# A change to a kernel

A Trainium2 kernel in raw Bass. Each change is traced through the code before it is run; then its result is given, and at the end why.

## The inputs

From the reference program:

~~~python
kernel_name = 'mk_gnn_resnorm_d2_gnn_r8_1ce8ad'
~~~

The reference program's inputs, by name, type and shape:

~~~text
x: float32 [6250, 128]
src: int32 [100000]
dst: int32 [100000]
edge_attr_64: float32 [100000, 64]
edge_weight: float32 [100000]
L0_gnn_We1: float32 [64, 128]
L0_gnn_be1: float32 [128]
L0_gnn_We2: float32 [128, 128]
L0_gnn_be2: float32 [128]
L0_gnn_Wt: float32 [1, 128]
L0_gnn_bt: float32 [128]
L0_gnn_Wn1: float32 [256, 128]
L0_gnn_bn1: float32 [128]
L0_gnn_Wn2: float32 [128, 128]
L0_gnn_bn2: float32 [128]
L1_gnn_W_rel0: float32 [128, 128]
L1_gnn_b_rel0: float32 [128]
L1_gnn_W_root0: float32 [128, 128]
L1_gnn_W_rel1: float32 [128, 128]
L1_gnn_b_rel1: float32 [128]
L1_gnn_W_root1: float32 [128, 128]
~~~

## The kernel

This version passes the check below. Parts that the changes do not touch are left out, as marked.

~~~python
import concourse.bass as bass
from concourse import mybir
from contextlib import ExitStack
def gnn_program(nc, x, src, dst, edge_attr, edge_time, We1, be1, We2, be2, Wt, bt, Wn1, bn1, Wn2, bn2,
                Wr0, br0, Wo0, Wr1, br1, Wo1, out):
    f32, bf16, i32 = mybir.dt.float32, mybir.dt.bfloat16, mybir.dt.int32
    ALU, ACT, AX = mybir.AluOpType, mybir.ActivationFunctionType, mybir.AxisListType
    P = 128
    N, F = x.shape
    E, CH = edge_attr.shape
    NT = -(-N // P)
    NP = NT * P
    WN = P
    NWIN = NP // WN
    TPG = 4
    GE = TPG * P
    NG = -(-E // GE)
    LAST = E - GE
    REPEATED = NG * GE - E
    U = 4
    assert NG % U == 0 and F == P
    HALVES = 2
# ... lines 23 to 28 stand in the diff
    NOWHERE = float(1 << 20)
    NPH = 3
    table = [nc.dram_tensor(f"table{i}", (NP, F), f32, kind="Internal").ap() for i in range(NPH)]
    ctx = ExitStack()
    with ctx:
        def sb(name, shape, dt=f32):
            return ctx.enter_context(nc.sbuf_tensor(name, shape, dt))
        def bank(name):
            return ctx.enter_context(nc.psum_tensor(name, [P, 512], f32))
        def sem(name):
            return ctx.enter_context(nc.semaphore(name))
        we1, we2 = sb("we1", [CH, P]), sb("we2", [P, P])
        wn1, wn2 = sb("wn1", [P, 2, P]), sb("wn2", [P, P])
        wr = [sb("wr0", [P, P]), sb("wr1", [P, P])]
        wo = [sb("wo0", [P, P]), sb("wo1", [P, P])]
        cols = sb("cols", [P, 4])
        be1_c, be2_c, wt_c, bt_c = (cols[:, i:i + 1] for i in range(4))
        bias_rows = sb("bias_rows", [P, NPH, P])
        bn2_row = sb("bn2_row", [1, P])
        ident = sb("ident", [P, P])
        iota = sb("iota", [P, WN])
        win_base = sb("win_base", [P, NWIN])
        ones = sb("ones", [P, P])
# ... lines 52 to 57 stand in the diff
        base_row = sb("base_row", [1, HALVES * P], i32)
        flag = sb("flag", [1, 1], i32)
        prep = own[:, 0:4 * HALVES * TPG, :].rearrange("p t f -> p (t f)").rearrange("p (a h e) -> p a h e", a=4, h=HALVES)
        dst_i, src_i = prep[:, 0].bitcast(i32), prep[:, 1].bitcast(i32)
        dst_g, src_g = prep[:, 2], prep[:, 3]
        lo, hi, base, over = (sb(n, [P, HALVES]) for n in ("lo", "hi", "base", "over"))
        over1, over_f = sb("over1", [P, 1]), sb("over_f", [1, 1])
        diag = sb("diag", [P, HALVES, P])
        ea = sb("ea", [P, U, TPG, CH])
        tsb = sb("tsb", [P, U, GE])
        eaT, h1, tw, efT = sb("eaT", [CH, 2, GE]), sb("h1", [P, 2, GE]), sb("tw", [P, 2, GE]), sb("efT", [P, 2, GE])
        idx = sb("idx", [P, U, TPG], i32)
        rows = sb("rows", [P, U, TPG, F])
        msg = sb("msg", [P, 2, TPG, F])
        onehot = sb("onehot", [P, 2, TPG, WN])
# ... lines 73 to 79 stand in the diff
        B = [bank(f"bank{i}") for i in range(8)]
        ps_t, ps_h, ps_e, ps_z, ps_s, ps_d = B[:6]
        def pair(i):
            return [B[2 * i], B[2 * i + 1]]
        SPAN = [(0, 4), (4, CT)]
        def width(t):
            return (SPAN[t][1] - SPAN[t][0]) * P
        def in_fm(t):
            return slice(SPAN[t][0] * P, SPAN[t][1] * P)
# ... lines 89 to 95 stand in the diff
        ea_in = [sem(f"ea_in{u}") for u in range(U)]
        ts_in = [sem(f"ts_in{u}") for u in range(U)]
# ... lines 98 to 104 stand in the diff
                eng.wait_ge(semaphore, value)
        def wait_alone(eng, semaphore, value):
            wait(eng, semaphore, value)
            if not isinstance(value, int):
                eng.sem_inc(s["passed_" + str(eng.engine).split(".")[-1]], 1)
        def over_chunks(eng, step):
            for c in range(2):
                step(c, c, 0)
            with eng.Fori(1, NCH // 2) as i:
# ... lines 114 to 124 stand in the diff
            for k in range(2 * U):
                step(k, k % U, k)
            with eng.Fori(2, NG // U) as i:
                for u in range(U):
                    step(i * U + u, u, i)
            for k in range(NG, NG + lags):
# ... lines 131 to 136 stand in the diff
        block = ctx.enter_context(nc.Block())
        @block.sync
        def _(sp):
            cursor = [0]
            def one(dst_ap, src_ap, semaphore):
                sp.dma_start(dst_ap, src_ap).then_inc(semaphore, 16)
            def load_rows(semaphore, frm, c, u):
                if isinstance(c, int) and c == NCH - 1 and frm.shape[0] < NP:
                    sp.dma_start(xs[:, u, 0:CT - 1, :],
                                 frm[c * CN:c * CN + (CT - 1) * P, :].rearrange("(t p) f -> p t f", p=P)).then_inc(semaphore, 16)
                    sp.dma_start(xs[0:TAIL, u, CT - 1, :], frm[N - TAIL:N, :]).then_inc(semaphore, 16)
                else:
                    sp.dma_start(xs[:, u, :, :],
                                 frm[bass.ds(c * CN, CN), :].rearrange("(t p) f -> p t f", p=P)).then_inc(semaphore, 32)
            def store_rows(m, to, c, u):
                if isinstance(c, int) and c == NCH - 1 and to.shape[0] < NP:
                    sp.dma_start(to[c * CN:c * CN + (CT - 1) * P, :].rearrange("(t p) f -> p t f", p=P),
                                 done_rows[:, u, 0:CT - 1, :]).then_inc(stored[m][u], 16)
                    sp.dma_start(to[N - TAIL:N, :], done_rows[0:TAIL, u, CT - 1, :]).then_inc(stored[m][u], 16)
# ... lines 156 to 172 stand in the diff
                one(bias_rows[:, m, :], v.rearrange("(a n) -> a n", a=1).to_broadcast((P, P)), s["weights"])
            one(bn2_row[:, :], bn2.rearrange("(a n) -> a n", a=1), s["weights"])
            for i, v in enumerate((be1, be2, None, bt)):
                one(cols[:, i:i + 1], Wt.rearrange("a n -> n a") if v is None else v.rearrange("(n a) -> n a", a=1), s["weights"])
# ... lines 177 to 185 stand in the diff
                sp.dma_start(ea[:, u, :, :], edge_attr[bass.ds(first, GE), :].rearrange("(p j) c -> p j c", j=TPG)).then_inc(ea_in[u], 16)
                wait_alone(sp, s["sig_done"], g - U + 1)
                sp.dma_start(tsb[:, u, :], edge_time[bass.ds(first, GE)].rearrange("(a e) -> a e", a=1).to_broadcast((P, GE))).then_inc(ts_in[u], 16)
            for g in range(U):
                edges(g, g, g)
            with sp.Fori(1, NG // U - 1) as i:
                for u in range(U):
# ... lines 193 to 206 stand in the diff
                    wait(sp, proj[m]["rows"], c)
                    load_rows(proj[m]["in0"], table[m], c, 0)
                    if m == 2:
                        load_rows(proj[m]["in1"], table[1], c, 1)
                load_own(0)
# ... lines 212 to 218 stand in the diff
            sp.wait_ge(stored[NPH][1], 16 * (NCH // 2))
        @block.gpsimd
# ... lines 221 to 226 stand in the diff
                                    pattern=[[-1, P]], channel_multiplier=1).then_inc(s["consts"], 1)
            nc.gpsimd.memset(ones[:, :], 1.0).then_inc(s["consts"], 1)
            nc.gpsimd.memset(ones16[:, :], 1.0).then_inc(s["consts"], 1)
            nc.gpsimd.iota(iota[:, :], pattern=[[1, WN]], base=0, channel_multiplier=0,
                           allow_small_or_imprecise_dtypes=True).then_inc(s["consts"], 1)
# ... lines 232 to 238 stand in the diff
            nc.gpsimd.affine_select(out=dst_g[:, 1, :], in_=dst_g[:, 1, :], compare_op=ALU.is_ge, fill=NOWHERE,
                                    base=GE * 2 * q - REPEATED, pattern=[[1, GE]], channel_multiplier=-GE * 2).then_inc(s["masked"], 1)
            for ph in range(NPH):
                table_stored(pool, ph)
                def group(g, u, i, ph=ph):
                    pool.wait_ge(s["idx_ready"], ph * NG + g + 1)
                    if ph == 0:
                        wait_alone(pool, s["c_done"], g - U + 1)
                    elif not isinstance(g, int) or g >= U:
                        wait_alone(pool, s["seg_done"], ph * NG + g - U + 1)
                    for j in range(TPG):
                        nc.gpsimd.indirect_dma_start(
                            rows[:, u, j, :], None, table[ph][:, :],
                            bass.IndirectOffsetOnAxis(ap=idx[:, u, j:j + 1], axis=0)).then_inc(gathered[u], 16)
                for g in range(U):
                    group(g, g, 0)
                with pool.Fori(1, NG // U) as i:
# ... lines 256 to 258 left out
        def _(act):
            def stage_idx(ph, g, u, i):
                if not (isinstance(g, int) and g < U):
                    before = ph * (NG // U) + (g // U if isinstance(g, int) else i)
                    act.wait_ge(gathered[u], 16 * TPG * before)
                nc.scalar.copy(idx[:, u, :], src_idx[:, bass.ds(g * TPG, TPG)]).then_inc(s["idx_ready"], 1)
            def turn(m, c, u):
                act.wait_ge(proj[m]["turned"], c + 1)
                wait(act, proj[m]["product"], c - 1 if m == 0 else c)
# ... lines 268 to 276 stand in the diff
                if has(k, 1):
                    g = k - 1
                    act.wait_ge(s["m1_done"], g + 1)
                    wait(act, s["m2_done"], g - 1)
                    nc.scalar.activation(h1[:, (u - 1) % 2, :], ps_h[:, :], ACT.Relu, bias=be1_c).then_inc(s["h_done"], 1)
                if has(k, 2):
                    g = k - 2
                    v = (u - 2) % U
                    use = g // U + 1 if isinstance(g, int) else (i + 1 if u >= 2 else i)
                    act.wait_ge(ts_in[v], 16 * use)
                    wait(act, s["b_done"], g - 1)
                    nc.scalar.activation(tw[:, v % 2, :].rearrange("f (j p) -> f j p", j=TPG),
                                         tsb[:, v, :].rearrange("f (p j) -> f j p", j=TPG),
# ... lines 290 to 294 left out
                    nc.scalar.activation(m, m, ACT.Relu).then_inc(s["r_done"], 1)
            over_steps(act, step, 5)
            def deviations(n, c, v):
                act.wait_ge(node[n]["mv"], c + 1)
                nc.scalar.activation(std[:, v, :], mv[:, v, :, 1], ACT.Sqrt, bias=eps_c[:, :]).then_inc(node[n]["std"], 1)
# ... lines 300 to 325 stand in the diff
                    nc.scalar.copy(idx[:, g, :], src_idx[:, g * TPG:(g + 1) * TPG]).then_inc(s["idx_ready"], 1)
                for g in range(U, 2 * U):
                    stage_idx(ph, g, g - U, 1)
                def round_(i):
                    for u in range(U):
                        stage_idx(ph, (i + 1) * U + u, u, i + 1)
                    turn(ph, i - 1, 0)
                round_(1)
                with act.Fori(2, NCH + 1) as i:
# ... lines 335 to 338 left out
                def relu(c, u, i):
                    act.wait_ge(node[1]["added"], c + 1)
                    wait(act, stored[2][u], 16 * i)
                    nc.scalar.activation(done_rows[:, u, :, :], nm[:, u, :, :], ACT.Relu).then_inc(node[1]["rows"], 1)
# ... lines 343 to 345 left out
                else:
                    deviations(2, 0, 0)
                    over_chunks(act, lambda c, u, i: norm(2, c, u, i))
        @block.tensor
        def _(pe):
            def transposes(dst_banks, src_of):
                for t in range(2):
                    for j in range(*SPAN[t]):
                        o = (j - SPAN[t][0]) * P
                        last = nc.tensor.transpose(dst_banks[t][:, o:o + P], src_of(j), ident[:, :])
# ... lines 356 to 365 stand in the diff
                for t in range(2):
                    for j in range(*SPAN[t]):
# ... lines 368 to 393 stand in the diff
                g = k - lag
                v = (u - lag) % U
                seq = ph * NG + g
                if ph == 0:
                    wait_alone(pe, s["r_done"], g + 1)
                    data = msg[:, v % 2, :, :]
                else:
                    use = ph * (NG // U) + (g // U + 1 if isinstance(g, int) else (i + 1))
                    wait_alone(pe, gathered[v], 16 * TPG * use)
                    data = rows[:, v, :, :]
                def window(oh, signal):
# ... lines 405 to 409 left out
                    last.then_inc(signal, 1)
# ... lines 411 to 417 left out
                else:
                    pe.wait_ge(s["oh_done"], seq + 1)
                    wait(pe, s["acc_done"], seq)
                    window(onehot[:, v % 2, :, :], s["seg_done"])
            def step_of(general):
                def step(k, u, i):
                    if has(k, 0):
                        use = k // U + 1 if isinstance(k, int) else i + 1
                        pe.wait_ge(ea_in[u], 16 * use)
# ... lines 427 to 430 left out
                    if has(k, 1):
                        g = k - 1
                        pe.wait_ge(s["a_done"], g + 1)
                        wait(pe, s["h_done"], g)
                        nc.tensor.matmul(ps_h[:, :], we1[:, :], eaT[:, (u - 1) % 2, :], start=True, stop=True).then_inc(s["m1_done"], 1)
                    if has(k, 2):
                        g = k - 2
                        pe.wait_ge(s["h_done"], g + 1)
                        wait(pe, s["b_done"], g)
                        nc.tensor.matmul(ps_e[:, :], we2[:, :], h1[:, (u - 2) % 2, :], start=True, stop=True).then_inc(s["m2_done"], 1)
                    if has(k, 3):
                        g = k - 3
                        pe.wait_ge(s["b_done"], g + 1)
                        wait(pe, s["c_done"], g)
                        for j in range(TPG):
                            last = nc.tensor.matmul(ps_z[:, j * P:(j + 1) * P], efT[:, (u - 3) % 2, j * P:(j + 1) * P],
                                                    wn1[:, 1, :], start=True, stop=True)
                        last.then_inc(s["m3_done"], 1)
                    if has(k, 4):
                        segment_sum(0, k, 4, u, i, general)
                return step
            def node_products(n):
                def chunk(c, u, i):
                    pe.wait_ge(node[n]["lhs"], c + 1)
                    wait(pe, node[n]["added"], c - 1)
# ... lines 456 to 471 stand in the diff
                        segment_sum(ph, g, 0, g, 0, general)
# ... lines 473 to 479 stand in the diff
                        round_(i)
                    with pe.Fori(NCH + 1, NG // U) as i:
                        for u in range(U):
                            segment_sum(ph, i * U + u, 0, u, i, general)
                    pe.wait_ge(proj[ph]["rows"], NCH)
                    over_chunks(pe, node_products(ph))
            spread = pe.value_load(flag[0:1, 0:1], min_val=0, max_val=1)
# ... lines 487 to 491 left out
        def _(dve):
            steps = [0]
            def link(ins):
                steps[0] += 1
                ins.then_inc(s["link"], 1)
                dve.wait_ge(s["link"], steps[0])
            def project(m, c, u, before):
                dve.wait_ge(proj[m]["product"], c + 1)
                if m == 0:
                    wait(dve, stored[0][u], 16 * before)
                for t in range(2):
                    a, b = SPAN[t]
                    to = done_rows[:, u, a:b, :] if m == 0 else own[:, bass.ds(c * CT + a, b - a), :] if m == 1 else nm[:, 0, a:b, :]
                    last = nc.vector.tensor_tensor(to, as_rows(pair(1)[t], t),
                                                   bias_rows[:, m:m + 1, :].to_broadcast((P, b - a, F)), ALU.add)
                if m == 2:
                    last.then_inc(s["own_part"], 1)
                    dve.wait_ge(s["own_part"], c + 1)
# ... lines 510 to 518 stand in the diff
            link(nc.vector.tensor_scalar(base[:, :], lo[:, :], float(NP - WN), None, ALU.min))
            link(nc.vector.tensor_tensor(over[:, :], hi[:, :], base[:, :], ALU.subtract))
            link(nc.vector.tensor_reduce(over1[:, :], over[:, :], AX.X, ALU.max))
            dve.wait_ge(s["consts"], 6)
            for h in range(HALVES):
# ... lines 524 to 548 stand in the diff
                last.then_inc(signal, 1)
            def fast_one_hots(ph, g, v):
                wait(dve, s["seg_done"], ph * NG + g - 1)
                one_hots(None, lambda j: dst_rel[:, bass.ds(g * TPG + j, 1)], v % 2, s["oh_done"])
            def fast_add(ph, g, at):
                seq = ph * NG + g
                dve.wait_ge(s["seg_done"], seq + 1)
                wait(dve, s["acc_done"], seq)
                if ph == 0:
                    o = degree[:, bass.ds(at, WN)]
                    nc.vector.tensor_tensor(o, o, ps_d[:, 0:WN], ALU.add)
                o = acc[ph][:, bass.ds(at, WN)]
                nc.vector.tensor_tensor(o, o, ps_s[:, 0:WN], ALU.add).then_inc(s["acc_done"], 1)
            def base_of(g):
                return dve.value_load(base_row[0:1, bass.ds(g, 1)], min_val=0, max_val=NP - WN)
            def all_windows(ph, g):
                seq = ph * NG + g
                def window(w, at, signal, value):
                    nc.vector.tensor_scalar(rel_w[:, :], dst_abs[:, bass.ds(g * TPG, TPG)], win_base[:, bass.ds(w, 1)], None,
                                            ALU.subtract).then_inc(s["gen_rel"], 1)
                    dve.wait_ge(s["gen_rel"], seq * NWIN + w + 1)
                    one_hots(None, lambda j: rel_w[:, j:j + 1], 0, s["gen_oh"])
                    dve.wait_ge(signal, value)
# ... lines 572 to 575 left out
                    nc.vector.tensor_tensor(o, o, ps_s[:, 0:WN], ALU.add).then_inc(s["gen_acc"], 1)
# ... lines 577 to 580 left out
                dve.sem_inc(s["acc_done"], 1)
            def step_of(general):
                def step(k, u, i):
                    if has(k, 0):
                        dve.wait_ge(s["t_done"], k + 1)
                        wait(dve, s["m1_done"], k - 1)
# ... lines 587 to 591 left out
                    if has(k, 2):
# ... lines 593 to 595 left out
                        wait(dve, s["m3_done"], g - 1)
                        nc.vector.scalar_tensor_tensor(out=efT[:, u % 2, :], in0=ps_e[:, :], scalar=be2_c, in1=tw[:, u % 2, :],
                                                       op0=ALU.add, op1=ALU.mult).then_inc(s["b_done"], 1)
                    if has(k, 3):
                        g = k - 3
                        v = (u - 3) % U
                        use = g // U + 1 if isinstance(g, int) else (i + 1 if u == 3 else i)
                        dve.wait_ge(s["m3_done"], g + 1)
                        dve.wait_ge(gathered[v], 16 * TPG * use)
                        wait(dve, s["seg_done"], g - 1)
                        nc.vector.tensor_tensor(msg[:, v % 2, :, :], ps_z[:, :].rearrange("p (j f) -> p j f", j=TPG),
                                                rows[:, v, :, :], ALU.add).then_inc(s["c_done"], 1)
                    if general and has(k, 4):
                        all_windows(0, k - 4)
                return step
            def norm_scale(n, c, u):
                dve.wait_ge(node[n]["std"], c + 1)
                nc.vector.reciprocal(rstd[:, u, :], std[:, u, :]).then_inc(node[n]["rstd"], 1)
# ... lines 614 to 619 stand in the diff
                    last = nc.vector.bn_stats(stats[:, v, j, :], nm[:, v, j, :])
                last.then_inc(node[n]["stats"], 1)
                wait_alone(dve, node[n]["stats"], c + 1)
# ... lines 623 to 641 stand in the diff
                                        ALU.mult).then_inc(node[n]["lhs"], 1)
            def add_own(n, c, v):
                dve.wait_ge(node[n]["product"], c + 1)
                if n == 1:
                    wait(dve, node[1]["rows"], c)
                for t in range(2):
                    a, b = SPAN[t]
                    last = nc.vector.tensor_tensor(nm[:, v, a:b, :], as_rows(pair(v)[t], t),
                                                   own[:, bass.ds(c * CT + a, b - a), :], ALU.add)
                last.then_inc(node[n]["added"], 1)
# ... lines 652 to 655 left out
            def nodes3(c, u, i):
# ... lines 657 to 659 left out
                if is_chunk(c + 1):
                    add_own(2, c + 1, (u + 1) % 2)
                    moments(2, c + 1, (u + 1) % 2)
            def inverse_degree(c):
                at = degree[:, bass.ds(c * CN, CN)]
                nc.vector.tensor_scalar(at, at, 1.0, None, ALU.max).then_inc(s["inverse"], 1)
                wait_alone(dve, s["inverse"], 2 * c + 1)
                nc.vector.reciprocal(at, at).then_inc(s["inverse"], 1)
# ... lines 668 to 675 stand in the diff
                            g = i * U + u
                            if general:
                                all_windows(ph, g)
                                continue
                            fast_one_hots(ph, g, u)
                            if not (first and u == 0):
# ... lines 682 to 690 stand in the diff
                            inverse_degree(i - 1)
                        project(ph, i - 1, 0, None)
                    with dve.Fori(NCH + 1, NG // U) as i:
                        groups(False, i)
                    if not general:
# ... lines 696 to 701 stand in the diff
                    else:
# ... lines 703 to 709 stand in the diff
            with dve.Else():
                all_phases(True)
_INS = ['x', 'src', 'dst', 'edge_attr_64', 'edge_weight', 'L0_gnn_We1', 'L0_gnn_be1', 'L0_gnn_We2', 'L0_gnn_be2',
        'L0_gnn_Wt', 'L0_gnn_bt', 'L0_gnn_Wn1', 'L0_gnn_bn1', 'L0_gnn_Wn2', 'L0_gnn_bn2', 'L1_gnn_W_rel0',
# ... lines 714 to 731 left out
~~~

## The check

Each version is built for the chip and then run in the instruction-level simulator with its race detector on. The run must end, and the outputs must be finite and agree with the reference within bounds. A version can fail by a data race, a semaphore race, a deadlock, NaN or inf, wrong values, a read of memory that it has not written, or a refusal by the build. The simulator fills memory that was never written with NaN and refuses most reads of bytes that still belong to an earlier tile.

## Change 1, to the kernel above

~~~diff
--- before.py
+++ after.py
@@ -23,6 +23,7 @@
     CT = 7
     NCH = NT // CT
     CN = CT * P
+    VT = 4
     assert NCH * CT == NT and NCH == 7
     TAIL = N - (NT - 1) * P
     EPS = 1e-5
@@ -52,6 +53,7 @@
         ones16 = sb("ones16", [P, P], bf16)
         acc_a, acc_b, degree = sb("acc_a", [P, NP]), sb("acc_b", [P, NP]), sb("degree", [P, NP])
         acc = [acc_a, acc_b, acc_a]
+        x_rows = acc_b[:, :].rearrange("p (t f) -> p t f", f=F)
         own = sb("own", [P, NT, F])
         GC = HALVES * P * TPG
         dst_abs, dst_rel, src_idx = sb("dst_abs", [P, GC]), sb("dst_rel", [P, GC]), sb("src_idx", [P, GC], i32)
@@ -73,7 +75,6 @@
         rel_w = sb("rel_w", [P, TPG])
         xs, fm = sb("xs", [P, 2, CT, F]), sb("fm", [P, 2, CN])
         nm, done_rows = sb("nm", [P, 2, CT, F]), sb("done_rows", [P, 2, CT, F])
-        deg_row = sb("deg_row", [1, 2, CN])
         stats, mv = sb("stats", [P, 2, CT, 6]), sb("mv", [P, 2, CT, 2])
         std, rstd, shift = (sb(n, [P, 2, CT]) for n in ("std", "rstd", "shift"))
         eps_c = sb("eps_c", [P, 1])
@@ -89,7 +90,7 @@
         def as_rows(bank_ap, t):
             return bank_ap[:, 0:width(t)].rearrange("p (t f) -> p t f", f=F)
         s = {n: sem(n) for n in (
-            "weights", "edges", "edge_pads", "first_weights", "consts", "ident_zero", "zeroed", "prep", "prep_pe", "masked", "lists_ready",
+            "weights", "src_in", "dst_in", "src_cast", "src_turned", "src_ready", "dst_turned", "bounds", "edge_pads", "first_weights", "consts", "ident_zero", "zeroed", "prep", "prep_pe", "masked", "lists_ready",
             "idx_ready", "t_done", "a_done", "m1_done", "h_done", "m2_done", "sig_done", "b_done", "m3_done",
             "c_done", "r_done", "oh_done", "seg_done", "acc_done", "gen_rel", "gen_oh", "gen_seg", "gen_acc",
             "link", "passed_SP", "passed_Pool", "passed_PE", "passed_DVE", "acc_a_clear", "own_part", "inverse")}
@@ -98,7 +99,8 @@
         gathered = [sem(f"gathered{u}") for u in range(U)]
         proj = [{n: sem(f"proj{m}_{n}") for n in ("in0", "in1", "turned", "fm", "product", "rows")} for m in range(NPH)]
         node = [{n: sem(f"node{m}_{n}") for n in (
-            "in0", "in1", "lhs", "product", "added", "stats", "mv", "std", "rstd", "shift", "rows")} for m in range(NPH)]
+            "in0", "in1", "lhs", "product", "added", "stats", "mv", "std", "rstd", "shift", "rows", "rows_v")} for m in range(NPH)]
+        x_in = [sem(f"x_in{c}") for c in range(NCH)]
         stored = [[sem(f"stored{m}_{u}") for u in range(2)] for m in range(NPH + 1)]
         def wait(eng, semaphore, value):
             if not isinstance(value, int) or value > 0:
@@ -114,11 +116,9 @@
                 for u in range(2):
                     step(2 * i + u, u, i)
             step(NCH - 1, (NCH - 1) % 2, (NCH - 1) // 2)
-        def over_chunks_ahead(eng, step):
+        def over_chunks_unrolled(eng, step):
             for c in range(NCH):
                 step(c, c % 2, c // 2)
-        def in_use(u, i, lead):
-            return i + (u + lead) // 2 + 1
         def is_chunk(c):
             return not isinstance(c, int) or c < NCH
         def over_steps(eng, step, lags):
@@ -131,6 +131,10 @@
                 step(k, k % U, k)
         def has(k, lag):
             return not isinstance(k, int) or 0 <= k - lag < NG
+        def rows_written(eng, n, c):
+            eng.wait_ge(node[n]["rows"], c + 1)
+            if n != 1:
+                eng.wait_ge(node[n]["rows_v"], c + 1)
         def table_stored(eng, m):
             eng.wait_ge(stored[m][0], 16 * (NCH // 2 + 1))
             eng.wait_ge(stored[m][1], 16 * (NCH // 2))
@@ -156,17 +160,25 @@
                 else:
                     sp.dma_start(to[bass.ds(c * CN, CN), :].rearrange("(t p) f -> p t f", p=P),
                                  done_rows[:, u, :, :]).then_inc(stored[m][u], 16)
-            for u in range(2):
-                load_rows(proj[0][f"in{u}"], x, u, u)
+            def load_x(c):
+                tiles = CT - (c == NCH - 1)
+                sp.dma_start(x_rows[:, c * CT:c * CT + tiles, :],
+                             x[c * CN:c * CN + tiles * P, :].rearrange("(t p) f -> p t f", p=P)).then_inc(x_in[c], 16)
+            load_x(0)
             one(wn1[:, :, :], Wn1.rearrange("(a k) n -> k a n", a=2), s["first_weights"])
             one(bias_rows[:, 0, :], bn1.rearrange("(a n) -> a n", a=1).to_broadcast((P, P)), s["first_weights"])
-            sp.wait_ge(s["edge_pads"], 2)
+            load_x(1)
+            sp.wait_ge(s["edge_pads"], 3)
             full = (NG - 1 - P) // 64 * 64
-            for to, frm in ((dst_i, dst), (src_i, src)):
-                one(to[:, 0, :], frm[0:P * GE].rearrange("(q e) -> q e", e=GE), s["edges"])
-                one(to[0:full, 1, :], frm[P * GE:(P + full) * GE].rearrange("(q e) -> q e", e=GE), s["edges"])
-                one(to[full:NG - 1 - P, 1, :], frm[(P + full) * GE:(NG - 1) * GE].rearrange("(q e) -> q e", e=GE), s["edges"])
-                one(to[NG - 1 - P:NG - P, 1, :], frm[LAST:E].rearrange("(q e) -> q e", e=GE), s["edges"])
+            for to, frm, got in ((src_i, src, "src_in"), (dst_i, dst, "dst_in")):
+                one(to[:, 0, :], frm[0:P * GE].rearrange("(q e) -> q e", e=GE), s[got])
+                one(to[0:full, 1, :], frm[P * GE:(P + full) * GE].rearrange("(q e) -> q e", e=GE), s[got])
+                one(to[full:NG - 1 - P, 1, :], frm[(P + full) * GE:(NG - 1) * GE].rearrange("(q e) -> q e", e=GE), s[got])
+                one(to[NG - 1 - P:NG - P, 1, :], frm[LAST:E].rearrange("(q e) -> q e", e=GE), s[got])
+                load_x(2 if to is src_i else 3)
+            for c in range(4, NCH):
+                load_x(c)
+            sp.dma_start(x_rows[0:TAIL, NT - 1, :], x[N - TAIL:N, :]).then_inc(x_in[NCH - 1], 16)
             for w, d in ((we1, We1), (we2, We2), (wn2, Wn2), (wr[0], Wr0), (wr[1], Wr1), (wo[0], Wo0), (wo[1], Wo1)):
                 one(w[:, :], d, s["weights"])
             for m, v in ((1, br0), (2, br1)):
@@ -177,9 +189,7 @@
             def nodes0(c, u, i):
                 wait(sp, proj[0]["rows"], c + 1)
                 store_rows(0, table[0], c, u)
-                if c + 2 < NCH:
-                    load_rows(proj[0][f"in{u}"], x, c + 2, u)
-            over_chunks_ahead(sp, nodes0)
+            over_chunks(sp, nodes0)
             def edges(g, u, i):
                 wait(sp, s["t_done"], g - U + 1)
                 first = LAST if isinstance(g, int) and g == NG - 1 else g * GE
@@ -193,14 +203,10 @@
                     edges(i * U + u, u, i)
             for g in range(NG - U, NG):
                 edges(g, g % U, g)
-            for u in range(2):
-                load_rows(node[0][f"in{u}"], x, u, u)
             def nodes1(c, u, i):
-                sp.wait_ge(node[0]["rows"], c + 1)
+                rows_written(sp, 0, c)
                 store_rows(1, table[1], c, u)
-                if c + 2 < NCH:
-                    load_rows(node[0][f"in{u}"], x, c + 2, u)
-            over_chunks_ahead(sp, nodes1)
+            over_chunks(sp, nodes1)
             for m in (1, 2):
                 table_stored(sp, m)
                 def load_own(c, m=m):
@@ -212,7 +218,7 @@
                 with sp.Fori(1, NCH) as c:
                     load_own(c)
                 def store(c, u, i, m=m):
-                    sp.wait_ge(node[m]["rows"], c + 1)
+                    rows_written(sp, m, c)
                     store_rows(m + 1, table[2] if m == 1 else out, c, u)
                 over_chunks(sp, store)
             sp.wait_ge(stored[NPH][0], 16 * (NCH // 2 + 2))
@@ -221,6 +227,7 @@
         def _(pool):
             nc.gpsimd.memset(dst_i[:, 1, :], 0).then_inc(s["edge_pads"], 1)
             nc.gpsimd.memset(src_i[:, 1, :], 0).then_inc(s["edge_pads"], 1)
+            nc.gpsimd.memset(x_rows[:, NT - 1, :], 0.0).then_inc(s["edge_pads"], 1)
             nc.gpsimd.memset(ident[:, :], 0.0).then_inc(s["ident_zero"], 1)
             pool.wait_ge(s["ident_zero"], 1)
             nc.gpsimd.affine_select(out=ident[:, :], in_=ident[:, :], compare_op=ALU.not_equal, fill=1.0, base=0,
@@ -232,7 +239,7 @@
             nc.gpsimd.iota(win_base[:, :], pattern=[[WN, NWIN]], base=0, channel_multiplier=0,
                            allow_small_or_imprecise_dtypes=True).then_inc(s["consts"], 1)
             nc.gpsimd.memset(eps_c[:, :], EPS).then_inc(s["consts"], 1)
-            for a in (acc_a, acc_b, degree):
+            for a in (acc_a, degree):
                 nc.gpsimd.memset(a[:, :], 0.0).then_inc(s["zeroed"], 1)
             pool.wait_ge(s["prep"], 1)
             q = NG - 1 - P
@@ -268,9 +275,11 @@
                 for t in range(2):
                     last = nc.scalar.copy(fm[:, u, in_fm(t)], pair(0)[t][:, 0:width(t)])
                 last.then_inc(proj[m]["fm"], 1)
+            act.wait_ge(s["src_in"], 64)
+            nc.scalar.copy(src_g[:, :, :], src_i[:, :, :]).then_inc(s["src_cast"], 1)
             over_chunks(act, lambda c, u, i: turn(0, c, u))
             act.wait_ge(s["weights"], 16 * 14)
-            act.wait_ge(s["lists_ready"], 1)
+            act.wait_ge(s["src_ready"], 1)
             def step(k, u, i):
                 if has(k, 0):
                     stage_idx(0, k, u, i)
@@ -300,26 +309,15 @@
             def norm(n, c, u, i):
                 act.wait_ge(node[n]["shift"], c + 1)
                 wait(act, stored[n + 1][u], 16 * i)
-                for j in range(CT):
+                for j in range(VT, CT):
                     last = nc.scalar.activation(done_rows[:, u, j, :], nm[:, u, j, :], ACT.Identity,
                                                 scale=rstd[:, u, j:j + 1], bias=shift[:, u, j:j + 1])
                 last.then_inc(node[n]["rows"], 1)
                 if is_chunk(c + 1):
                     deviations(n, c + 1, (u + 1) % 2)
-            def stationary(c, u):
-                wait(act, node[0]["product"], c - 1)
-                nc.scalar.copy(deg_row[:, u, :], degree[0:1, bass.ds(c * CN, CN)])
-                nc.scalar.copy(fm[:, u, :], acc_a[:, bass.ds(c * CN, CN)]).then_inc(node[0]["lhs"], 1)
-            def nodes1(c, u, i):
-                if is_chunk(c + 2):
-                    stationary(c + 2, u)
-                norm(0, c, u, i)
-            act.wait_ge(s["acc_done"], NG)
             table_stored(act, 0)
-            stationary(0, 0)
-            stationary(1, 1)
             deviations(0, 0, 0)
-            over_chunks_ahead(act, nodes1)
+            over_chunks(act, lambda c, u, i: norm(0, c, u, i))
             for ph in (1, 2):
                 for g in range(U):
                     act.wait_ge(gathered[g], 16 * TPG * ph * (NG // U))
@@ -356,10 +354,9 @@
                 return last
             pe.wait_ge(s["consts"], 6)
             pe.wait_ge(s["first_weights"], 32)
-            def turn(m, c, u, use):
-                pe.wait_ge(proj[m]["in0" if m else f"in{u}"], 32 * use)
+            def turn(m, c, rows_ap):
                 wait(pe, proj[m]["fm"], c)
-                transposes(pair(0), lambda j: xs[:, u, j, :]).then_inc(proj[m]["turned"], 1)
+                transposes(pair(0), rows_ap).then_inc(proj[m]["turned"], 1)
             def product(m, c, u, w):
                 pe.wait_ge(proj[m]["fm"], c + 1)
                 wait(pe, proj[m]["rows"], c)
@@ -368,26 +365,32 @@
                         o = (j - SPAN[t][0]) * P
                         last = nc.tensor.matmul(pair(1)[t][:, o:o + P], fm[:, u, j * P:(j + 1) * P], w, start=True, stop=True)
                 last.then_inc(proj[m]["product"], 1)
-            def nodes0(c, u, i):
-                if is_chunk(c + 1):
-                    turn(0, c + 1, (u + 1) % 2, in_use(u, i, 1))
-                product(0, c, u, wn1[:, 0, :])
-            turn(0, 0, 0, 1)
-            over_chunks(pe, nodes0)
-            pe.wait_ge(s["prep"], 2)
-            nc.tensor.transpose(B[6][0:1, 0:P], over1[:, :], ident[:, :])
-            for h in range(HALVES):
-                nc.tensor.transpose(B[6][0:1, (h + 1) * P:(h + 2) * P], base[:, h:h + 1], ident[:, :])
-            for h in range(HALVES):
-                last = nc.tensor.matmul(B[7][:, h * P:(h + 1) * P], ones[:, :], diag[:, h, :], start=True, stop=True)
-            pe.wait_ge(s["masked"], 1)
-            pe.wait_ge(proj[0]["rows"], NCH)
-            for n, lists in enumerate((dst_g, src_g)):
+            def turn_lists(lists, banks, signal):
                 for h in range(HALVES):
                     for j in range(TPG):
                         v = lists[:, h, :].rearrange("q (p j) -> q j p", j=TPG)[:, j, :]
-                        last = nc.tensor.transpose(B[2 * n + h][:, j * P:(j + 1) * P], v, ident[:, :])
-            last.then_inc(s["prep_pe"], 1)
+                        last = nc.tensor.transpose(banks[h][:, j * P:(j + 1) * P], v, ident[:, :])
+                last.then_inc(signal, 1)
+            def turn_x(c):
+                pe.wait_ge(x_in[c], 32 if c == NCH - 1 else 16)
+                turn(0, c, lambda j: x_rows[:, c * CT + j, :])
+            turn_x(0)
+            for c in range(NCH):
+                if c + 1 < NCH:
+                    turn_x(c + 1)
+                product(0, c, c % 2, wn1[:, 0, :])
+                if c == 2:
+                    pe.wait_ge(s["src_cast"], 1)
+                    turn_lists(src_g, [B[4], B[5]], s["src_turned"])
+            pe.wait_ge(s["masked"], 1)
+            turn_lists(dst_g, [B[6], B[7]], s["dst_turned"])
+            pe.wait_ge(s["prep"], 2)
+            nc.tensor.transpose(B[0][0:1, 0:P], over1[:, :], ident[:, :])
+            for h in range(HALVES):
+                nc.tensor.transpose(B[0][0:1, (h + 1) * P:(h + 2) * P], base[:, h:h + 1], ident[:, :])
+            for h in range(HALVES):
+                last = nc.tensor.matmul(B[1][:, h * P:(h + 1) * P], ones[:, :], diag[:, h, :], start=True, stop=True)
+            last.then_inc(s["bounds"], 1)
             pe.wait_ge(s["weights"], 16 * 14)
             pe.wait_ge(s["lists_ready"], 1)
             def segment_sum(ph, k, lag, u, i, general):
@@ -456,16 +459,23 @@
                     for t in range(2):
                         for j in range(*SPAN[t]):
                             o = (j - SPAN[t][0]) * P
-                            at = pair(u)[t][:, o:o + P]
-                            last = nc.tensor.matmul(at, fm[:, u, j * P:(j + 1) * P], wn2[:, :] if n == 0 else wr[n - 1][:, :],
-                                                    start=True, stop=(n > 0))
-                            if n == 0:
-                                last = nc.tensor.matmul(at, deg_row[:, u, j * P:(j + 1) * P], bn2_row[:, :], start=False, stop=True)
+                            last = nc.tensor.matmul(pair(u)[t][:, o:o + P], fm[:, u, j * P:(j + 1) * P], wr[n - 1][:, :],
+                                                    start=True, stop=True)
                     last.then_inc(node[n]["product"], 1)
                 return chunk
+            def message_products(c, u, i):
+                wait(pe, node[0]["added"], c - 1)
+                for t in range(2):
+                    for j in range(*SPAN[t]):
+                        at = pair(u)[t][:, (j - SPAN[t][0]) * P:(j - SPAN[t][0] + 1) * P]
+                        nodes_of = slice(c * CN + j * P, c * CN + (j + 1) * P)
+                        nc.tensor.matmul(at, acc_a[:, nodes_of], wn2[:, :], start=True, stop=False)
+                        last = nc.tensor.matmul(at, degree[0:1, nodes_of], bn2_row[:, :], start=False, stop=True)
+                last.then_inc(node[0]["product"], 1)
             def all_phases(general):
                 over_steps(pe, step_of(general), 5)
-                over_chunks(pe, node_products(0))
+                pe.wait_ge(s["acc_done"], NG)
+                over_chunks_unrolled(pe, message_products)
                 for ph in (1, 2):
                     pe.wait_ge(node[ph - 1]["added"], NCH)
                     for g in range(U):
@@ -473,7 +483,8 @@
                     def round_(i, ph=ph):
                         for u in range(U):
                             segment_sum(ph, i * U + u, 0, u, i, general)
-                        turn(ph, i - 1, 0, i)
+                        pe.wait_ge(proj[ph]["in0"], 32 * i)
+                        turn(ph, i - 1, lambda j: xs[:, 0, j, :])
                         product(ph, i - 1, 0, wo[ph - 1][:, :])
                     round_(1)
                     with pe.Fori(2, NCH + 1) as i:
@@ -510,9 +521,8 @@
                     dve.wait_ge(proj[2]["in1"], 32 * (c + 1))
                     last = nc.vector.tensor_tensor(own[:, bass.ds(c * CT, CT), :], nm[:, 0, :, :], xs[:, 1, :, :], ALU.add)
                 last.then_inc(proj[m]["rows"], 1)
-            dve.wait_ge(s["edges"], 16 * 8)
+            dve.wait_ge(s["dst_in"], 16 * 4)
             link(nc.vector.tensor_copy(dst_g[:, :, :], dst_i[:, :, :]))
-            nc.vector.tensor_copy(src_g[:, :, :], src_i[:, :, :])
             nc.vector.tensor_reduce(lo[:, :], dst_g[:, :, :], AX.X, ALU.min)
             nc.vector.tensor_reduce(hi[:, :], dst_g[:, :, :], AX.X, ALU.max).then_inc(s["prep"], 1)
             dve.wait_ge(s["prep"], 1)
@@ -524,25 +534,31 @@
                 last = nc.vector.tensor_scalar(diag[:, h, :], ident[:, :], base[:, h:h + 1], None, ALU.mult)
             last.then_inc(s["prep"], 1)
             dve.wait_ge(s["first_weights"], 32)
-            over_chunks(dve, lambda c, u, i: project(0, c, u, i))
-            dve.wait_ge(s["prep_pe"], 1)
-            link(nc.vector.tensor_reduce(over_f[:, :], B[6][0:1, 0:P], AX.X, ALU.max))
-            nc.vector.tensor_scalar(flag[:, :], over_f[:, :], float(WN), None, ALU.is_ge)
-            nc.vector.tensor_copy(base_row[:, :], B[6][0:1, P:(1 + HALVES) * P])
+            for c in range(NCH):
+                project(0, c, c % 2, c // 2)
+                if c == 2:
+                    dve.wait_ge(s["src_turned"], 1)
+                    for h in range(HALVES):
+                        to = src_idx[:, h * P * TPG:(h + 1) * P * TPG].rearrange("p (q j) -> p q j", j=TPG)
+                        last = nc.vector.tensor_copy(to, B[4 + h][:, :].rearrange("p (j q) -> p q j", j=TPG))
+                    last.then_inc(s["src_ready"], 1)
+            dve.wait_ge(s["dst_turned"], 1)
             for h in range(HALVES):
                 to = dst_abs[:, h * P * TPG:(h + 1) * P * TPG].rearrange("p (q j) -> p q j", j=TPG)
-                nc.vector.tensor_copy(to, B[h][:, :].rearrange("p (j q) -> p q j", j=TPG))
-                to = src_idx[:, h * P * TPG:(h + 1) * P * TPG].rearrange("p (q j) -> p q j", j=TPG)
-                last = nc.vector.tensor_copy(to, B[2 + h][:, :].rearrange("p (j q) -> p q j", j=TPG))
+                last = nc.vector.tensor_copy(to, B[6 + h][:, :].rearrange("p (j q) -> p q j", j=TPG))
             link(last)
+            dve.wait_ge(s["bounds"], 1)
+            link(nc.vector.tensor_reduce(over_f[:, :], B[0][0:1, 0:P], AX.X, ALU.max))
+            nc.vector.tensor_scalar(flag[:, :], over_f[:, :], float(WN), None, ALU.is_ge)
+            nc.vector.tensor_copy(base_row[:, :], B[0][0:1, P:(1 + HALVES) * P])
             for h in range(HALVES):
                 to, frm = (a[:, h * P * TPG:(h + 1) * P * TPG].rearrange("p (q j) -> p q j", j=TPG) for a in (dst_rel, dst_abs))
                 for j in range(TPG):
-                    last = nc.vector.tensor_tensor(to[:, :, j], frm[:, :, j], B[7][:, h * P:(h + 1) * P], ALU.subtract)
+                    last = nc.vector.tensor_tensor(to[:, :, j], frm[:, :, j], B[1][:, h * P:(h + 1) * P], ALU.subtract)
             last.then_inc(s["lists_ready"], 1)
             dve.wait_ge(s["lists_ready"], 1)
             dve.wait_ge(s["weights"], 16 * 14)
-            dve.wait_ge(s["zeroed"], 3)
+            dve.wait_ge(s["zeroed"], 2)
             def one_hots(seq, cols_ap, v, signal):
                 for j in range(TPG):
                     last = nc.vector.tensor_scalar(onehot[:, v, j, :], iota[:, :], cols_ap(j), None, ALU.is_equal)
@@ -614,6 +630,11 @@
                 dve.wait_ge(node[n]["rstd"], c + 1)
                 nc.vector.scalar_tensor_tensor(out=shift[:, u, :], in0=mv[:, u, :, 0], scalar=-1.0, in1=rstd[:, u, :],
                                                op0=ALU.mult, op1=ALU.mult).then_inc(node[n]["shift"], 1)
+                wait(dve, stored[n + 1][u], 16 * (c // 2))
+                for j in range(VT):
+                    last = nc.vector.tensor_scalar(done_rows[:, u, j, :], nm[:, u, j, :], mv[:, u, j, 0:1], rstd[:, u, j:j + 1],
+                                                   ALU.subtract, ALU.mult)
+                last.then_inc(node[n]["rows_v"], 1)
             def moments(n, c, v):
                 dve.wait_ge(node[n]["added"], c + 1)
                 for j in range(CT):
@@ -623,19 +644,18 @@
                 for j in range(CT):
                     last = nc.vector.bn_aggr(mv[:, v, j, :], stats[:, v, j, :])
                 last.then_inc(node[n]["mv"], 1)
-            def messages_and_x(c, v, use):
+            def messages_and_x(c, v):
                 dve.wait_ge(node[0]["product"], c + 1)
-                dve.wait_ge(node[0][f"in{v}"], 32 * use)
                 for t in range(2):
                     a, b = SPAN[t]
-                    last = nc.vector.scalar_tensor_tensor(out=nm[:, v, a:b, :], in0=xs[:, v, a:b, :], scalar=2.0,
+                    last = nc.vector.scalar_tensor_tensor(out=nm[:, v, a:b, :], in0=x_rows[:, c * CT + a:c * CT + b, :], scalar=2.0,
                                                           in1=as_rows(pair(v)[t], t), op0=ALU.mult, op1=ALU.add)
                 last.then_inc(node[0]["added"], 1)
                 moments(0, c, v)
             def nodes1(c, u, i):
                 norm_scale(0, c, u)
                 if is_chunk(c + 1):
-                    messages_and_x(c + 1, (u + 1) % 2, in_use(u, i, 1))
+                    messages_and_x(c + 1, (u + 1) % 2)
             def means(n, c, u):
                 wait(dve, node[n]["product"], c - 1)
                 nc.vector.tensor_tensor(fm[:, u, :], acc[n][:, bass.ds(c * CN, CN)], degree[:, bass.ds(c * CN, CN)],
@@ -668,8 +688,11 @@
             def all_phases(general):
                 over_steps(dve, step_of(general), 6)
                 dve.wait_ge(s["acc_done"], NG)
-                messages_and_x(0, 0, 1)
-                over_chunks(dve, nodes1)
+                table_stored(dve, 0)
+                messages_and_x(0, 0)
+                over_chunks_unrolled(dve, nodes1)
+                nc.vector.memset(acc_b[:, :], 0.0).then_inc(s["acc_a_clear"], 1)
+                dve.wait_ge(s["acc_a_clear"], 1)
                 for ph in (1, 2):
                     def groups(first, i, ph=ph):
                         for u in range(U):
@@ -682,9 +705,7 @@
                                 fast_add(ph, g - 1, base_of(g - 1))
                     groups(True, 0)
                     if ph == 1:
-                        dve.wait_ge(node[0]["lhs"], NCH)
                         nc.vector.memset(acc_a[:, :], 0.0).then_inc(s["acc_a_clear"], 1)
-                        dve.wait_ge(s["acc_a_clear"], 1)
                     with dve.Fori(1, NCH + 1) as i:
                         groups(False, i)
                         if ph == 1:
@@ -696,6 +717,8 @@
                         fast_add(ph, NG - 1, base_of(NG - 1))
                     dve.wait_ge(s["acc_done"], (ph + 1) * NG)
                     dve.wait_ge(proj[ph]["rows"], NCH)
+                    if ph == 2:
+                        table_stored(dve, 2)
                     means(ph, 0, 0)
                     if ph == 1:
                         over_chunks(dve, nodes2)
@@ -703,7 +726,7 @@
                         means(2, 1, 1)
                         add_own(2, 0, 0)
                         moments(2, 0, 0)
-                        over_chunks_ahead(dve, nodes3)
+                        over_chunks_unrolled(dve, nodes3)
             spread = dve.value_load(flag[0:1, 0:1], min_val=0, max_val=1)
             with dve.If(spread == 0):
                 all_phases(False)
~~~

### Trace

1. Hunks in diff order.
 - Constants: `VT = 4`; `x_rows`, an alias of `acc_b`; `deg_row` removed.
 - Semaphores: `src_in`, `dst_in`, `src_cast`, `src_turned`, `src_ready`, `dst_turned`, `bounds`, `rows_v` and `x_in[7]` added.
 - Helpers: `over_chunks_unrolled`, `rows_written`; `in_use` gone.
 - SP: `load_x` into `x_rows`, split list loads, looped stores, no second load of x.
 - Pool: memset of the last x tile; `acc_b` no longer zeroed.
 - ACT: casts the source list, waits `src_ready`, normalises tiles 4 to 6; `stationary` gone.
 - PE: `turn_x`; lists into B4 to B7; bounds into B0/B1; `message_products` reads `acc_a` and `degree`.
 - DVE: reordered list work, tiles 0 to 3 of the norm, `acc_b` memset, two `table_stored` waits.

2. Loading x. NT = 49, CN = 896. `load_x(0)` fills tiles 0..6. `load_x(6)` takes 6 tiles, rows 5376..6143, tiles 42..47. The tail DMA writes `x_rows[0:TAIL, 48]`. Does the memset of tile 48 race with it? Pool raises `edge_pads` three times, and SP passes `sp.wait_ge(s["edge_pads"], 3)` before the tail DMA; loads 0 and 1 issued earlier do not touch tile 48. `x_in[6]` gets 16 + 16 and PE waits 32; the others get 16. Only full sums are waited for, as the Trainium skill's DMA page requires. All 128 partitions of tile 48 are written before its transpose.

3. Lists. Each takes four DMAs, 64 in all; ACT waits `src_in` 64, DVE `dst_in` 16*4. ACT writes `src_g`, PE waits `src_cast`. Pool changes `dst_g` after `prep` 1, raised by the `hi` reduction that follows `lo`; PE transposes after `masked`. These are disjoint quarters of `prep`, a slice of `own`, which is next written in phase 1.

4. Can the start deadlock? ACT waits for the source DMAs before its first `turn`; those depend only on Pool's memsets. PE at c=2 does `turn_x(3)`, `product(2)`, waits `src_cast`, then raises `src_turned`. DVE finishes `project(2)`, which raises `rows` to 3, then waits `src_turned`. PE's `product(3)` needs `rows` 3, already given. `project(2)` waits `stored[0][0]` 16, which SP gives after `rows` 1; no wait SP makes earlier depends on DVE. No cycle.

5. PSUM in setup. x turns use B0/B1, products B2/B3, source lists B4/B5, destination lists B6/B7. Bounds reuse B0/B1: were ACT's reads done? `product(6)` waits `fm` 7, which follows ACT's last copy. B0 holds columns 0..383 and B1 columns 0..255. DVE reads them after `bounds`. PE's edge phase rewrites B0 to B5 only after `lists_ready`, raised after DVE's last read of B1 and, earlier in its queue, of B4 to B7.

6. Does ACT start the edges too early on `src_ready`? It copies only `src_idx`, both halves of which precede that increment; its PSUM reads wait on PE. Pool's gathers still have `table_stored(pool, 0)`. `dst_abs` feeds `dst_rel` after `link(last)`, and `over_f` feeds `flag` after a link.

7. `message_products`. The removed block held `act.wait_ge(s["acc_done"], NG)`; PE now has `pe.wait_ge(s["acc_done"], NG)`. `acc_a` is feature by node, so `acc_a[:, nodes_of]` is a legal [128,128] stationary operand; `degree[0:1, ...]` against `bn2_row` is K = 1. Both are fp32. Each start=True is followed at once by its start=False partner on the same columns, so the bank-wide clear of the written bits hurts no open group. For c=2, B0/B1 are rewritten after `added` 1, chunk 0's read; c=6 waits `added` 5. Earlier users of B0 to B3 end before `acc_done` NG through the step chain.

8. The alias. Phase 0 accumulates into `acc[0]`, which is `acc_a`, so x survives in `acc_b` until `messages_and_x(6)`. DVE sees the loads through `x_in`, `turned`, `fm`, `product`. The memset of `acc_b` comes after `over_chunks_unrolled(dve, nodes1)`, where `moments(0, 6)` waited `added` 7, and PE's transposes ended long before. `acc_a_clear` reaches 1 and is waited for before phase 1 adds. Zeroing by Pool is thereby replaced, and `zeroed` 2 matches two memsets.

9. `acc_a` memset in phase 1: its old waits on `lhs` and on its own completion are gone. PE's reads end before `node[0]["product"]` 7, which DVE passed. The next touch is the phase 2 add. Is the memset complete then? Later DVE adds raise `acc_done`, and DVE waits `acc_done` 2*NG before phase 2. Completion in order is the assumption, since ScalarE and VectorE are strict FIFO; later held increments and waits lie between. The same holds for `degree`, inverted after its PE reads.

10. Split norm. `(nm - mean) * rstd` equals scale `rstd` with bias `-mean*rstd`. Two fp32 [P,1] scalars share a dtype. `rstd` is waited for; `mv` follows through `std`. DVE writes `done_rows[:, u, 0:4]`, ACT 4..6: disjoint. For c=2 DVE waits `stored[n+1][0]` 16, for c=6 48, matching ACT's 16*i; c is an int because both callers are unrolled.

11. Is `done_rows` free of the previous phase's stores? `table_stored(dve, 0)` and `table_stored(dve, 2)` stand before the first such writes. SP's `rows_written` waits both `rows` and `rows_v` for n = 0 and 2; for n = 1 ACT alone writes with relu, and only `rows` is waited for.

12. Could DVE overwrite `nm` under ACT? At chunk c it writes slot (c+1)%2, read by ACT for c-1. `norm_scale(c)` waits `std` c+1, and `deviations(c)` is issued after ACT's activations of c-1. This also covers `mv` and `shift`.

13. `xs` is now loaded first in phase 1: PE waits `in0` 32*i before each turn. SP's looped stores use i and u as the other stores do; table 0 has NP rows, so chunk 6 is one DMA: 4 and 3 stores of 16, as `table_stored` expects. `nodes2` and the body of `nodes3` are not fully printed.

14. Weighing: no open fault was found. The riskiest access is the reuse of `acc_b` for x, closed by the memset after the last `added` wait together with `dve.wait_ge(s["acc_a_clear"], 1)`. The unwaited `acc_a` memset comes next, covered by later `acc_done` waits. The version is expected to pass.

Verdict before the run: it passes the check (chance of passing: 84 in 100).

### Result

The version passed the check.

## Why change 1 passed

A near version failed with a data race:

~~~text
RaceCondition: Serialization hazard (Pool instruction with Q7 core 6 writing SBUF partitions 96-111 then Pool instruction with Q7 core 0 writing SBUF partitions 96-111): the earlier instruction is Pool instruction #6 and engine Pool is only synchronized with Pool instructions through #4 when the current instruction issues; two Q7 cores both reading, or both writing, the same 16 SBUF partitions at the same time can corrupt data and hang the Pool engine (seen on trn2 hardware). Make the Pool engine wait for the earlier instruction's completion before it issues the current one.
Earlier instruction:
[cut]
~~~

From that version to this one (the hunks that bear on the fault; 9 others are left out):

~~~diff
--- before.py
+++ after.py
@@ -229,5 +228,5 @@
             nc.gpsimd.memset(dst_i[:, 1, :], 0).then_inc(s["edge_pads"], 1)
             nc.gpsimd.memset(src_i[:, 1, :], 0).then_inc(s["edge_pads"], 1)
-            nc.gpsimd.memset(x_rows[96:P, NT - 1, :], 0.0).then_inc(s["edge_pads"], 1)
+            nc.gpsimd.memset(x_rows[:, NT - 1, :], 0.0).then_inc(s["edge_pads"], 1)
             nc.gpsimd.memset(ident[:, :], 0.0).then_inc(s["ident_zero"], 1)
             pool.wait_ge(s["ident_zero"], 1)
~~~

The easiest place to break was the new Pool memset of the last x tile, and what keeps it right is its start partition: `nc.gpsimd.memset(x_rows[:, NT - 1, :], 0.0)`. In the near version the line read `x_rows[96:P, NT - 1, :]`, which covers the padding only where `TAIL` is at least 96.

The settled rule is that a Pool compute instruction counts its Q7 cores from the operand's start partition. From start 96, core 0 takes partitions 96 to 111; from start 0, core 6 takes them (16*6 = 96). The message names exactly "Q7 core 6 writing SBUF partitions 96-111 then Pool instruction with Q7 core 0 writing SBUF partitions 96-111". The memset in front, of `src_i[:, 1, :]`, starts at 0 and no Pool wait stands between the two, so the pair is likely that memset and the 96-start one; the message cuts the names. The bytes differ, but the rule stated in the message is about the partitions; it asks for a Pool wait for completion, and a common start partition removes the clash without one.

With `[:, NT - 1, :]` each core keeps its own 16 partitions through these neighbouring Pool instructions. The Trainium skill says that consecutive Pool instructions are no barrier between the cores. The wider memset also zeroes rows that the tail DMA rewrites; `sp.wait_ge(s["edge_pads"], 3)` orders those two.

The trace in hindsight. The forecast was right. The trace did not reach the deciding risk: step 2 tested the new memset only against the tail DMA, closed by `edge_pads` 3, and never against the Pool instructions beside it. Step 14 named the `acc_b` reuse as riskiest, while the near run points at the memset's start partition. Recounted and sound: rows 5376 to 6143, `x_in[6]` 32, `added` 1 and 5, 48 stored at c=6, 4 and 3 stores. Step 9 rested on in-order completion for the unwaited `acc_a` memset; the simulator accepted it, and the chip was not run. Step 13 left `nodes2` and `nodes3` partly unread. For the simulator, the pass settles the doubts over `xs`, `done_rows` and bank reuse on the path that ran.

To carry over. When a change adds a Pool memset on a partition slice, compare its start partition with that of the neighbouring Pool instructions: a different start can give the same 16 partitions to another Q7 core, and where both instructions write those partitions that needs a Pool wait for completion or an explicit drain even where the bytes differ.
